# A change to a kernel

A Trainium2 kernel in raw Bass. Each change is traced through the code before it is run; then its result is given, and at the end why.

## The inputs

From the reference program:

~~~python
kernel_name = 'mk_sandwich_d1_jaxref_r8_809da3'
~~~

The reference program's inputs, by name, type and shape:

~~~text
L0_attn_x: float32 [16, 512, 128]
L0_attn_Wq: float32 [128, 128]
L0_attn_bq: float32 [128]
L0_attn_Wk: float32 [128, 128]
L0_attn_bk: float32 [128]
L0_attn_Wv: float32 [128, 128]
L0_ffn_wqkv: float32 [2, 128, 1536]
L0_ffn_q_scale: float32 [2, 64]
L0_ffn_k_scale: float32 [2, 64]
L0_ffn_wo: float32 [2, 512, 128]
L0_ffn_ln_g: float32 [2, 128]
L0_ffn_ln_b: float32 [2, 128]
L0_ffn_w1: float32 [2, 128, 682]
L0_ffn_b1: float32 [2, 682]
L0_ffn_w2: float32 [2, 341, 128]
L0_ffn_b2: float32 [2, 128]
~~~

## The kernel

This version passes the check below. Parts that the changes do not touch are left out, as marked.

~~~python
from contextlib import ExitStack
from itertools import count
import numpy as np
import concourse.bass as bass
from concourse import mybir
F32 = mybir.dt.float32
BF16 = mybir.dt.bfloat16
F32R = mybir.dt.float32r
I32 = mybir.dt.int32
ALU = mybir.AluOpType
ACT = mybir.ActivationFunctionType
AXX = mybir.AxisListType.X
P = 128
SEQS, SEQ, DIM = 16, 512, 128
TILES = SEQ // P
NT = SEQS * TILES
DEPTH, HEADS, DH, WIN = 2, 8, 64, 64
INNER = HEADS * DH
PAIRS = HEADS // 2
HID = DIM * 4 * 2 // 3
CH = 3
HC = (HID + CH) // CH
HL = HID - (CH - 1) * HC
# ... lines 24 to 36 left out
def shape_constants():
# ... lines 38 to 58 left out
    scale = np.power(base[None, :], power[:, None]).astype(np.float32)
    scale = np.concatenate([scale, scale], axis=-1)
# ... lines 61 to 78 left out
class Tile:
    def __init__(self, layer, batch, j):
        self.layer, self.batch, self.slot = layer, batch + j // TILES, j % TILES
        self.n = self.batch * TILES + self.slot
    def back(self, k):
        return Tile(self.layer, self.batch, self.slot - k)
    def there(self):
        return not isinstance(self.n, int) or 0 <= self.n < NT
    def at(self, n):
        return isinstance(self.n, int) and self.n == n
    def done(self, per=1):
        return (self.layer * NT + self.n + 1) * per
    def pair(self):
        return self.layer * (NT // 2) + self.batch * (TILES // 2) + self.slot // 2 + 1
    def x_bank(self):
        return 1 if self.layer and self.at(0) else 2
    def opens_pair(self):
        return self.slot % 2 == 0 and self.there()
# ... lines 97 to 104 left out
def seq_steps(eng, begun, lag, body, beside):
    for s in range(begun, FFN_HEAD):
        body(s, s)
    with eng.Fori(FFN_HEAD, SEQS) as s:
        body(s, None)
    for s in range(SEQS, SEQS + max(lag, TAIL)):
        if s < SEQS + lag:
            body(s, s)
        if s < SEQS + TAIL:
            beside(s - SEQS)
def on(n, back):
    return n is None or 0 <= n - back < SEQS
def past(n, back):
    return n is None or n - back >= 0
class Newton:
    def __init__(self, dve, nc, sem, base, v, half, y, tmp):
        self.dve, self.nc, self.sem, self.base = dve, nc, sem, base
        self.v, self.half, self.y, self.tmp = v, half, y, tmp
    def seed(self):
        v = self.nc.vector
        v.tensor_scalar(self.half, self.v, -0.5, None, ALU.mult).then_inc(self.sem, 1)
        v.tensor_scalar(self.tmp.bitcast(I32), self.v.bitcast(I32), 1, None, ALU.logical_shift_right).then_inc(self.sem, 1)
    def guess(self):
        self.dve.wait_ge(self.sem, self.base + 2)
        self.nc.vector.tensor_scalar(self.y.bitcast(I32), self.tmp.bitcast(I32), -1.0, RSQRT_SEED,
                                     ALU.mult, ALU.add).then_inc(self.sem, 1)
    def square(self, k):
        self.dve.wait_ge(self.sem, self.base + 3 + 3 * k)
        self.nc.vector.tensor_tensor(self.tmp, self.y, self.y, ALU.mult).then_inc(self.sem, 1)
    def times_v(self, k):
        self.dve.wait_ge(self.sem, self.base + 4 + 3 * k)
        self.nc.vector.tensor_tensor(self.tmp, self.tmp, self.half, ALU.mult).then_inc(self.sem, 1)
    def update(self, k):
        self.dve.wait_ge(self.sem, self.base + 5 + 3 * k)
        self.nc.vector.scalar_tensor_tensor(out=self.y, in0=self.tmp, scalar=1.5, in1=self.y,
                                            op0=ALU.add, op1=ALU.mult).then_inc(self.sem, 1)
    def whole(self):
# ... lines 142 to 147 left out
def build(nc, x, wr, br, wqkv, qks, wo, lgb, w1, b1, w2, ident, shift, decay, ret_cols, ident2, rot, mask, out):
    with ExitStack() as ctx:
        def sb(name, shape, dt=F32):
            return ctx.enter_context(nc.sbuf_tensor(name, shape, dt))
        def sem(name):
            return ctx.enter_context(nc.semaphore(name))
        x1 = sb("x1", [P, NT, DIM])
        xf = sb("xf", [P, NT, DIM])
# ... lines 156 to 165 left out
        eps_s = sb("eps_s", [P, 1])
        stats = sb("stats", [P, 3, TILES, 6])
        e_tmp = sb("e_tmp", [P, 6, NT])
# ... lines 169 to 174 stand in the diff
        r_nb = sb("r_nb", [P, 2, 3 * TILES, 2])
        var, std, nbias = (sb(n, [P, 2, 3 * TILES]) for n in ("var", "std", "nbias"))
        xn = sb("xn", [P, TILES, P])
# ... lines 178 to 210 left out
        w2_s = sb("w2_s", [HC, CH, P])
# ... lines 212 to 233 left out
        ps = ctx.enter_context(nc.psum_tensor("ps", [P, 8, 512], F32))
# ... lines 235 to 247 left out
        stream = sem("stream")
# ... lines 249 to 257 left out
        qk_ready, qkT_done, qkT_in = sem("qk_ready"), sem("qkT_done"), sem("qkT_in")
        s_done, smax_done, p_ready = sem("s_done"), sem("smax_done"), sem("p_ready")
        pT_done, pT_in, pv_done = sem("pT_done"), sem("pT_in"), sem("pv_done")
        rsum_ready, pn_ready, oT_in = sem("rsum_ready"), sem("pn_ready"), sem("oT_in")
        wo_done, x_attn = sem("wo_done"), sem("x_attn")
        h_st, h_step, mom_ready, mom_moved = sem("h_st"), sem("h_step"), sem("mom_ready"), sem("mom_moved")
# ... lines 264 to 269 stand in the diff
        w1_done, gelu_done, u_ready, w2_done = sem("w1_done"), sem("gelu_done"), sem("u_ready"), sem("w2_done")
        e_st, e_mv, e_var, e_root, e_scal, e_scaled, e_sum, stored = (sem(n) for n in (
            "e_st", "e_mv", "e_var", "e_root", "e_scal", "e_scaled", "e_sum", "stored"))
        N_CONSTS, N_TABLES, N_RET_W, N_ATTN_W, N_FFN_W = 3, 3, 3, 3, 4
        SETUPS = 17
        H_STEPS = 5
        PARTS = ((0, SEQS - 2), (SEQS - 2, SEQS))
# ... lines 277 to 282 stand in the diff
            return 1 if r < SEQS - 2 else 6
        def score_bank(r):
            return 5 if r < SEQS - 1 else 3
        def state_bank(r):
            return 6 if r < SEQS - 1 else 4
# ... lines 288 to 293 stand in the diff
        out_v = out.rearrange("(b t p) d -> b p t d", t=TILES, p=P)
        block = ctx.enter_context(nc.Block())
        @block.sync
        def _(sp):
            for s in range(SEQS):
                if s:
                    sp.wait_ge(x_in, 16 * s)
                nc.sync.dma_start(seq_rows(x1, s), x_v[s]).then_inc(x_in, 16)
# ... lines 302 to 308 left out
            for l in range(DEPTH):
                sp.wait_ge(stream, SEQS * l + 1)
                def fetch(t):
                    if t.opens_pair():
                        nc.sync.dma_start(xpair[:, t.slot // 2], xf[:, bass.ds(t.n, 2), :]).then_inc(xpair_in[t.slot // 2], 16)
                def step(t):
                    if t.there():
                        sp.wait_ge(v_in, t.done())
                        nc.sync.dma_start(vb[WIN:P, t.slot], va[0:WIN, t.slot]).then_inc(vb_in[t.slot], 16)
                        if t.slot < TILES - 1:
                            nc.sync.dma_start(vb[0:WIN, t.slot + 1], va[WIN:P, t.slot]).then_inc(vb_in[t.slot + 1], 16)
                        if t.at(2):
                            sp.wait_ge(stream, SEQS * l + 2)
                        fetch(t.back(-2))
                        if t.at(4):
# ... lines 324 to 333 stand in the diff
                (hT[:, :, 0:1], 0.0),
                (vb[0:WIN, 0], 0.0),
                (u[96:P, CH - 1, :], 1.0),
# ... lines 337 to 343 left out
                (eps_t[:, :], EPS),
                (minus_half[:, :], -0.5),
                (minus_half8[:, :], -0.5),
                (minus_one[:, :], -1.0),
# ... lines 348 to 357 left out
            def step(t, between=None):
                sums(t.back(1))
                scale(t.back(1))
                normalise_p(t.back(2), 0)
                if between:
                    between()
                normalise_p(t.back(2), 1)
            def sums(b):
                if b.there():
# ... lines 367 to 369 left out
                    nc.gpsimd.tensor_tensor(qk_sum[:, :, :], qk_c[:, :, :], qk_s[:, :, :], ALU.add).then_inc(summed, 1)
            def scale(b):
                if b.there():
                    pool.wait_ge(summed, b.done())
                    pool.wait_ge(rn_ready, b.done())
                    for w in range(2):
                        part = qk_sum[:, w, :].rearrange("p (h d) -> p h d", d=DH)
                        nc.gpsimd.tensor_tensor(part, part, rn[:, w * HEADS:(w + 1) * HEADS].unsqueeze(2).to_broadcast(
                            [P, HEADS, DH]), ALU.mult).then_inc(qk_ready, 1)
            def normalise_p(e, a):
                if e.there():
                    pool.wait_ge(rsum_ready, 2 * e.done() - 1 + a)
                    part = prob[:, a * PAIRS:(a + 1) * PAIRS, :]
                    nc.gpsimd.tensor_tensor(part, part, rsum[:, a * PAIRS:(a + 1) * PAIRS].unsqueeze(2).to_broadcast(
                        [P, PAIRS, P]), ALU.mult).then_inc(pn_ready, 1)
# ... lines 385 to 390 left out
            def roots(n):
# ... lines 392 to 395 left out
                nc.gpsimd.tensor_tensor(v, v, ret_c[:, 10:18], ALU.mult).then_inc(r_scaled, 1)
                pool.wait_ge(r_scaled, k)
                nc.gpsimd.tensor_tensor(v, v, ret_c[:, 2:10], ALU.add).then_inc(r_eps, 1)
                pool.wait_ge(r_eps, k)
                pool.wait_ge(on_ready, min(n - 4, SEQS))
                nc.gpsimd.tensor_tensor(r, v, minus_half8[:, :], ALU.pow).then_inc(r_root, 1)
                pool.wait_ge(r_root, k)
                nc.gpsimd.tensor_tensor(b, mean2, r, ALU.mult).then_inc(r_nm, 1)
                pool.wait_ge(r_nm, k)
                nc.gpsimd.tensor_tensor(b, b, minus_half8[:, :], ALU.mult).then_inc(scal_ready, 1)
            def ret(n):
# ... lines 407 to 411 left out
                if n < SEQS:
                    if n > 2:
                        pool.wait_ge(ret_w_done, n - 2)
                    affine(xn_r[n % 3], x1[:, n * TILES:(n + 1) * TILES, :], n, 0).then_inc(xn_ready, 1)
# ... lines 416 to 422 left out
            def last_norm(n):
                if 0 <= n - 5:
                    r = n - 5
                    affine(xf[:, r * TILES:(r + 1) * TILES, :], x1[:, r * TILES:(r + 1) * TILES, :], n, 1).then_inc(stream, 1)
            def add(n):
                if 0 <= n - 3 < SEQS:
                    r = n - 3
                    rows = x1[:, r * TILES:(r + 1) * TILES, :]
                    pool.wait_ge(on_ready, r + 1)
                    nc.gpsimd.tensor_tensor(rows, rows, on_s[:, :, :], ALU.add).then_inc(x1_ready, 1)
# ... lines 433 to 437 left out
            for n in range(RET_LAST):
# ... lines 439 to 444 left out
                elif n == SEQS + 2:
                    sums(Tile(0, 0, 1))
                    add(n - 1)
                    scale(Tile(0, 0, 1))
# ... lines 449 to 453 left out
                    add(n)
                    scale(Tile(0, 0, 2))
# ... lines 456 to 461 left out
                if n == SEQS + 3:
                    step(Tile(0, 0, 4))
            for l in range(DEPTH):
                tile_steps(pool, l, BEGUN[l], NT - 1, step)
                def ffn(s, n):
                    if on(n, 0):
# ... lines 468 to 487 stand in the diff
                    hs = hn[:, :, :].rearrange("p t (a d) -> p (t a) d", a=2)
                    def scalars(k):
# ... lines 490 to 493 left out
                    if n == FFN_HEAD - 1:
                        pool.wait_ge(norm_ready, 2 * l + 2)
                        if l + 1 < DEPTH:
                            split_wqkv(l + 2)
                    if past(n, 1):
                        pool.wait_ge(hnT_done, g)
                    nc.gpsimd.tensor_tensor(hs, xs, scalars(0), ALU.mult).then_inc(hn_scaled, 1)
                    pool.wait_ge(hn_scaled, g + 1)
                    nc.gpsimd.tensor_tensor(hs, hs, scalars(1), ALU.add).then_inc(hn_ready, 1)
                step(Tile(l, SEQS - 1, TILES - 1), between=lambda: ffn(0, 0))
                step(Tile(l, SEQS - 1, TILES))
                ffn(1, 1)
# ... lines 506 to 512 stand in the diff
            nc.scalar.dma_start(br_s[:, :], br).then_inc(ret_w_in, 16)
            nc.scalar.dma_start(id_f[:, :], ident).then_inc(consts_in, 16)
# ... lines 515 to 522 left out
            def load_ffn(l):
                nc.scalar.dma_start(w1_s[:, :], w1[l]).then_inc(ffn_w_in, 16)
                nc.scalar.dma_start(w2_s[:, :, :], w2[l]).then_inc(ffn_w_in, 16)
# ... lines 526 to 532 left out
            def exponentials(t, a):
# ... lines 534 to 536 left out
                for i in range(PAIRS):
                    j = a * PAIRS + i
                    last = nc.scalar.activation(prob[:, j, :], ps[:, 3 + a, i * P:(i + 1) * P], ACT.Exp,
                                                bias=smax[:, j:j + 1], accum_out=psum_p[:, j:j + 1])
# ... lines 541 to 553 left out
            def step(t):
                if t.at(4):
                    if t.layer:
                        act.wait_ge(stream, SEQS * (t.layer + 1))
                    load_ffn(t.layer)
                if t.back(1).there():
                    squares(t.back(1))
                evict(t)
                norms(t)
                exponents(t)
            def norms(t):
                if t.at(FOLD):
                    act.wait_ge(f_diff, t.layer + 1)
                    nc.scalar.activation(h_mom[:, 3, 0:n0, :].rearrange("p n a -> p (n a)"), h_diff[:, 0:2 * n0], ACT.Square,
                                         scale=(DIM / 8.0) ** 0.5).then_inc(f_sq, 1)
                if t.at(FOLD + 1):
                    act.wait_ge(f_read, t.layer + 1)
                    nc.scalar.activation(f_var[:, :, 1], f_d, ACT.Square, scale=(DIM / 16.0) ** 0.5).then_inc(f_sq2, 1)
                if t.at(FOLD + 2):
                    act.wait_ge(f_veps, t.layer + 1)
                    nc.scalar.activation(f_ln, f_root[:, :, 3], ACT.Ln).then_inc(f_lnd, 1)
                    act.wait_ge(f_lnd, t.layer + 1)
                    nc.scalar.activation(f_root[:, :, 1:3], f_ln.unsqueeze(2).to_broadcast([P, n0, 2]), ACT.Exp,
                                         scale=-0.5).then_inc(f_seed, 1)
# ... lines 578 to 594 left out
            def exponents(t):
# ... lines 596 to 609 left out
                if b.there():
# ... lines 611 to 613 left out
                    nc.scalar.activation(root[:, :, 1:3], ln_v[:, :].unsqueeze(2).to_broadcast([P, 16, 2]), ACT.Exp,
                                         scale=-0.5).then_inc(root_seed, 1)
# ... lines 616 to 619 left out
            def squared_diff(n):
# ... lines 621 to 624 left out
                nc.scalar.activation(r_st[:, n % 2, j, 4], r_diff[:, j], ACT.Square, scale=(DIM / 4.0) ** 0.5).then_inc(sq_ready, 1)
# ... lines 626 to 630 left out
            def ret(n):
# ... lines 632 to 639 left out
                if 0 <= n - 4 < SEQS:
# ... lines 641 to 644 left out
                    for i in range(TILES):
                        last = nc.scalar.activation(on_s[:, i, :], ps[:, ret_bank(r), i * P:(i + 1) * P], ACT.Identity,
                                                    bias=nbias[:, (n - 1) % 2, 2 * TILES + i:2 * TILES + i + 1],
                                                    scale=r_st[:, (n - 1) % 2, 2 * TILES + i, 1:2])
                    last.then_inc(on_ready, 1)
                if 0 <= n - 2 < SEQS:
                    r = n - 2
                    act.wait_ge(rv_done, r + 1)
                    nc.scalar.activation(v_r[r % 2], ps[:, 4, :], ACT.Copy, scale=ret_c[:, 0:1]).then_inc(rv_in, 1)
# ... lines 654 to 661 left out
                if n < ROOTS_FROM:
                    act.wait_ge(var_ready, n + 1)
                    nc.scalar.activation(std[:, n % 2, 0:2 * TILES], var[:, n % 2, 0:2 * TILES], ACT.Sqrt, bias=eps_s[:, 0:1],
                                         scale=1.0 / DIM)
                    nc.scalar.activation(std[:, n % 2, 2 * TILES:], var[:, n % 2, 2 * TILES:], ACT.Sqrt, bias=ret_c[:, 1:2],
                                         scale=1.0 / DIM).then_inc(std_ready, 1)
# ... lines 668 to 699 left out
            for l in range(DEPTH):
                tile_steps(act, l, BEGUN[l], NT + 1, step)
                def ffn(s, n):
                    g = l * SEQS + s
                    def gelu(c):
                        r = g - 2
                        act.wait_ge(w1_done, CH * r + c + 1)
                        rows = HC if c < CH - 1 else HL
                        if past(n, 3):
                            act.wait_ge(u_ready, CH * (r - 1) + c + 1)
                        nc.scalar.activation(gl[c][0:rows, :], ps[0:rows, W1_BANKS[c][1], :], ACT.Gelu,
                                             bias=b1_s[0:rows, 1, c:c + 1]).then_inc(gelu_done, 1)
                    if n == 3 and l + 1 < DEPTH:
                        act.wait_ge(x_attn, NT * (l + 1))
# ... lines 714 to 720 left out
                    if on(n, 1) and n != 2:
# ... lines 722 to 724 left out
                        for part, dst, src in ((slice(64, P), slice(0, 1), norm0[64:P, bass.ds(s - 1, 1)]),
                                               (slice(0, 64), slice(0, SEQ), ps[0:64, 1, :]),
                                               (slice(64, P), slice(1, SEQ + 1), ps[64:P, 1, :])):
                            if dst.stop == SEQ:
                                act.wait_ge(hnT_done, r + 1)
                            last = nc.scalar.activation(hnT[part, dst], src, ACT.Identity,
                                                        bias=lgb_s[part, 1:2], scale=lgb_s[part, 0:1])
                        last.then_inc(hnT_in, 1)
                    if on(n, 2):
                        gelu(1)
                    if on(n, 1):
                        r = g - 1
                        act.wait_ge(hnT_in, r + 1)
                        if past(n, 2):
                            act.wait_ge(w1_done, CH * r)
                        nc.scalar.activation(hnT_hl[:, 0, :].bitcast(F32R), hnT[:, 0:SEQ], ACT.Copy).then_inc(hnT_hi, 1)
                    if on(n, 2):
                        gelu(2)
                    if n == FFN_HEAD - 3 and l + 1 < DEPTH:
                        split_wqkv(l + 2)
                def whole(s, n):
# ... lines 746 to 757 stand in the diff
                            nc.scalar.preload_act_table_set("natural_log_exp_and_others")
                        step(Tile(l + 1, 0, k))
                evict(Tile(l, SEQS - 1, TILES + 1))
                act.wait_ge(ffn_w_in, 16 * N_FFN_W * (l + 1))
                nc.scalar.activation(w1_hl[:, 0, :].bitcast(F32R), w1_s[:, :], ACT.Copy).then_inc(w1_hi, 1)
                exponents(Tile(l, SEQS - 1, TILES + 1))
# ... lines 764 to 770 stand in the diff
            places = count()
            def take_wait():
                col = next(places) % WAITS
                nc.vector.memset(waited[:, col:col + 1], 0.0)
            def spread(src, st_sem, s):
                take_wait()
                for i in range(TILES):
                    nc.vector.bn_stats(stats[:, 0, i, :], src(i)).then_inc(st_sem, 1)
                dve.wait_ge(st_sem, TILES * (s + 1))
                take_wait()
                for i in range(TILES):
                    last = nc.vector.bn_aggr(mv[:, i, :], stats[:, 0, i, :])
                return last
            def moments_of(k, src):
                take_wait()
# ... lines 786 to 788 left out
            def fold(n):
# ... lines 790 to 797 left out
                nc.vector.tensor_reduce(out=r_st[:, m, j, 2:4], in_=halves[:, j, 1:3, :], axis=AXX, op=ALU.add).then_inc(sum_ready, 1)
            def variance(n):
# ... lines 800 to 802 left out
                nc.vector.tensor_reduce(out=var[:, m, j], in_=r_st[:, m, j, 3:5], axis=AXX, op=ALU.add).then_inc(var_ready, 1)
            def ret(n):
# ... lines 805 to 820 left out
                if 0 <= n - 2 < SEQS:
# ... lines 822 to 825 left out
                    nc.vector.tensor_tensor(s_r[:, :].rearrange("p (t i) -> p t i", t=TILES),
                                            ps[:, score_bank(r), :].rearrange("p (t i) -> p t i", t=TILES),
                                            decay_s[:, :].unsqueeze(1).to_broadcast([P, TILES, P]), ALU.mult).then_inc(decayed, 1)
                if n < ROOTS_FROM:
# ... lines 830 to 833 left out
                    if n > 6:
                        dve.wait_ge(stream, n - 6)
# ... lines 836 to 839 left out
                    nc.vector.tensor_reduce(out=r_nb[:, m, :, 0], in_=r_st[:, m, :, 0:3], axis=AXX, op=ALU.mult).then_inc(nb_step, 1)
                    dve.wait_ge(nb_step, n + 1)
                    nc.vector.tensor_reduce(out=nbias[:, m, :], in_=r_nb[:, m, :, :], axis=AXX, op=ALU.add).then_inc(scal_ready, 1)
                if 0 <= n - 2 < SEQS:
                    r = n - 2
                    for c in (1, 2):
# ... lines 846 to 849 left out
                        nc.vector.scalar_tensor_tensor(out=state[:, c, :], in0=state[:, c - 1, :], scalar=GAMMA ** float(P),
                                                       in1=ps[:, state_bank(r), c * P:(c + 1) * P], op0=ALU.mult,
                                                       op1=ALU.add).then_inc(state_step if c == 1 else state_in, 1)
            def prepare():
                dve.wait_ge(ret_w_in, 16 * N_RET_W)
                nc.vector.tensor_reduce(out=w_sum[:, :], in_=wr_s[:, :, :], axis=AXX, op=ALU.add).then_inc(w_prep, 1)
# ... lines 856 to 881 left out
            def fold_rows(l):
                dve.wait_ge(h_st, NT * l + n0)
# ... lines 884 to 888 left out
                nc.vector.tensor_reduce(out=several(slice(0, 3, 2), 0, n0), in_=st[:, :, 1:3, :], axis=AXX, op=ALU.add).then_inc(f_sum, 1)
            def spread_of_halves(l):
                dve.wait_ge(f_sum, l + 1)
                dve.wait_ge(f_sq, l + 1)
                nc.vector.tensor_reduce(out=flat(1, 0, n0), in_=several(slice(2, 4), 0, n0), axis=AXX, op=ALU.add).then_inc(mom_ready, 1)
# ... lines 894 to 901 left out
            def variance_of_rows(l):
                dve.wait_ge(f_sq2, l + 1)
                nc.vector.tensor_reduce(out=f_d, in_=f_var, axis=AXX, op=ALU.add).then_inc(f_v, 1)
# ... lines 905 to 928 left out
            def last_join(l):
                a, b = n0, NT
                total, diff, var = (e_tmp[:, i, a:b] for i in range(3))
# ... lines 932 to 937 left out
            def last_roots(l, k):
                a, b, own = n0, NT, H_STEPS * l
                total, diff, var, half, y, tmp = (e_tmp[:, i, a:b] for i in range(6))
# ... lines 941 to 968 left out
            def statistics(w):
                dve.wait_ge(x_attn, w.done())
                take_wait()
                nc.vector.bn_stats(h_stats[:, w.n, 0, :], xf[:, w.n, 0:64])
                nc.vector.bn_stats(h_stats[:, w.n, 1, :], xf[:, w.n, 64:P]).then_inc(h_st, 1)
            def step(t, front=True, rest=True):
# ... lines 975 to 996 left out
                if front:
# ... lines 998 to 1007 left out
                    if b.there():
                        nc.vector.tensor_reduce(out=ss[:, :, 0], in_=sq[:, :].rearrange("p (h d) -> p h d", d=DH),
                                                axis=AXX, op=ALU.add).then_inc(ss_raw, 1)
# ... lines 1011 to 1013 left out
                    if b.there():
                        rotate(qk_c, 0, slice(1, 2), 0, 0, DH).then_inc(rotated, 1)
# ... lines 1016 to 1034 left out
                if b.there():
                    dve.wait_ge(root_seed, b.done())
                    nc.vector.tensor_reduce(out=step_s[:, :, 0], in_=root[:, :, 1:5], axis=AXX, op=ALU.mult).then_inc(step_t, 1)
                if b.there():
                    dve.wait_ge(step_t, b.done())
                    nc.vector.tensor_reduce(out=root[:, :, 0], in_=step_s[:, :, :], axis=AXX, op=ALU.add).then_inc(step_done, 1)
                if b.there():
# ... lines 1042 to 1044 left out
                    nc.vector.tensor_reduce(out=rn[:, :], in_=root[:, :, 0:2], axis=AXX, op=ALU.mult).then_inc(rn_ready, 1)
# ... lines 1046 to 1048 left out
                if o.there():
# ... lines 1050 to 1054 left out
                    nc.vector.tensor_tensor(xf[:, o.n, :], xf[:, o.n, :], ps[:, 2, 2 * P:3 * P], ALU.add).then_inc(x_attn, 1)
# ... lines 1056 to 1073 left out
            for l in range(DEPTH):
                tile_steps(dve, l, BEGUN[l], NT + 1, step)
                def ffn(s, n):
# ... lines 1077 to 1081 left out
                    if on(n, 1) and n != 2:
                        split_hn(g)
                    if on(n, 2):
                        r = g - 2
                        for c in range(CH):
# ... lines 1087 to 1090 left out
                            dve.wait_ge(gelu_done, CH * r + c + 1)
                            if past(n, 3):
                                dve.wait_ge(w2_done, CH * (r - 1) + c + 1)
                            rows = HC if c < CH - 1 else HL
# ... lines 1095 to 1118 stand in the diff
                        dve.wait_ge(hnT_lo, g)
                    for part, dst, src in ((slice(64, P), slice(0, 1), norm0[64:P, s:s + 1]),
                                           (slice(0, 64), slice(0, SEQ), ps[0:64, 1, :]),
                                           (slice(64, P), slice(1, SEQ + 1), ps[64:P, 1, :])):
                        if dst.stop == SEQ:
                            dve.wait_ge(hnT_done, g + 1)
                        last = nc.vector.tensor_scalar(hnT[part, dst], src, lgb_s[part, 0:1], lgb_s[part, 1:2], ALU.mult, ALU.add)
# ... lines 1126 to 1130 left out
                def add_last(l):
                    n = NT - 1
                    dve.wait_ge(wo_done, NT * (l + 1))
                    nc.vector.tensor_tensor(xf[:, n, :], xf[:, n, :], ps[:, 2, 2 * P:3 * P], ALU.add).then_inc(x_attn, 1)
                late = [Tile(l, SEQS - 1, TILES + k) for k in (1, 2, 3, 4)]
                step(late[0], rest=False)
# ... lines 1137 to 1151 left out
        def _(pe):
# ... lines 1153 to 1155 left out
            mm = nc.tensor.matmul
# ... lines 1157 to 1178 left out
            def ret(n):
                if 0 <= n - 2 < SEQS:
# ... lines 1181 to 1187 left out
                    mm(ps[:, 3, :], wz[:, 0, :], xT, start=True, stop=True).then_inc(z_done, 1)
# ... lines 1189 to 1254 left out
            def step(t, front=True, rest=True, behind_values=None, between=None):
# ... lines 1256 to 1258 left out
                if front and t.at(1):
                    pe.wait_ge(wqkv_lo, t.layer + 1)
                if t.at(1):
                    pe.wait_ge(wqkv_lo, t.layer + 1)
# ... lines 1263 to 1267 left out
                    if t.layer:
                        pe.wait_ge(gelu_done, CH * SEQS * t.layer)
                        pe.wait_ge(u_ready, CH * SEQS * t.layer)
# ... lines 1271 to 1285 left out
                def scores():
# ... lines 1287 to 1289 left out
                    if d.there():
                        pe.wait_ge(qkT_in, d.done(2))
                        rows = [slice(par * DH, (par + 1) * DH) for par in range(2)]
                        for par, r in enumerate(rows):
# ... lines 1294 to 1297 left out
                            else:
                                mm(ps[:, 3 + par, :], id2_b[r, :], mask_b[r, 512:1024], start=True, stop=False,
                                   skip_group_check=True)
                        for i in range(PAIRS):
                            for half in range(2):
# ... lines 1303 to 1305 left out
                                for par, r in enumerate(rows):
                                    last = mm(ps[half * WIN:(half + 1) * WIN, 3 + par, (i + 1) * P - (hi - lo):(i + 1) * P],
# ... lines 1308 to 1311 left out
                if front and b.there():
                    pe.wait_ge(hT_lo, b.pair())
                    if b.back(1).there():
                        pe.wait_ge(rotated, b.back(1).done())
                    for w in range(2):
                        project(w).then_inc(qk_done, 1)
                if not rest:
                    return
                if t.at(4) and t.layer:
                    pe.wait_ge(stream, SEQS * (t.layer + 1))
                if o.there():
                    pe.wait_ge(pT_in, o.done(2))
                    pe.wait_ge(vb_in[o.slot], (16 if o.slot == 0 else 32) * (o.layer * SEQS + o.batch + 1))
                    if o.back(1).there():
                        pe.wait_ge(oT_in, o.back(1).done())
                    for i in range(HEADS):
                        j, par = i % 2 * PAIRS + i // 2, i % 2
                        for half, values in enumerate((vb, va)):
                            q = slice(half * WIN, (half + 1) * WIN)
                            last = mm(ps[par * DH:(par + 1) * DH, 7, i // 2 * P + q.start:i // 2 * P + q.stop],
                                      values[:, o.slot, i, :], pT[:, j, q], start=True, stop=True)
                    last.then_inc(pv_done, 1)
                if behind_values:
                    behind_values()
                if t.at(2) and not t.layer:
                    pe.wait_ge(decayed, SEQS - 1)
                    pe.wait_ge(state_in, SEQS - 1)
                    pe.wait_ge(xnT_in, SEQS)
                if d.there():
                    for w in range(2):
# ... lines 1342 to 1347 left out
                if b.there():
                    if b.back(4).there():
                        pe.wait_ge(x_attn, b.back(4).done())
                    elif b.back(1).there():
# ... lines 1352 to 1354 left out
                if t.opens_pair():
                    if t.back(1).there():
                        pe.wait_ge(v_in, t.back(1).done())
                    if t.at(0) and t.layer:
                        pe.wait_ge(hnT_in, SEQS * t.layer)
                    pe.wait_ge(xpair_in[t.slot // 2], 16 * (t.layer * SEQS + t.batch + 1))
# ... lines 1361 to 1389 left out
            for l in range(DEPTH):
                tile_steps(pe, l, BEGUN[l], NT + 1, step)
                def parts(s, n):
                    g = l * SEQS + s
                    def w1_product(c):
                        r = g - 2
                        rows = HC if c < CH - 1 else HL
                        if c == 0:
                            pe.wait_ge(hnT_lo, r + 1)
                        if past(n, 3):
                            pe.wait_ge(u_ready, CH * (r - 1) + c + 1)
                        for h in range(2):
                            cols = slice(h * HID + c * HC, h * HID + c * HC + rows)
                            for w_part, x_part in ((0, 0), (0, 1), (1, 0)):
                                last = mm(ps[0:rows, W1_BANKS[c][h], :], w1_hl[:, w_part, cols].bitcast(F32R),
                                          hnT_hl[:, x_part, :].bitcast(F32R), start=(w_part + x_part == 0), stop=(w_part == 1))
                        last.then_inc(w1_done, 1)
                    def transpose_hn():
                        r = g - 1
                        pe.wait_ge(hn_ready, r + 1)
                        if past(n, 2):
# ... lines 1411 to 1413 left out
                        last.then_inc(hnT_done, 1)
                    def w2_product(chunks):
                        r = g - 3
# ... lines 1417 to 1423 stand in the diff
                def ffn(s, n):
                    g = l * SEQS + s
                    w1_product, transpose_hn, w2_product = parts(s, n)
                    if on(n, 2):
                        w1_product(0)
                    if on(n, 1) and n != 3:
                        transpose_hn()
                    if n in (4, 8):
                        pe.wait_ge(stream, SEQS + g - 3)
# ... lines 1433 to 1436 left out
                    if on(n, 2):
                        w1_product(1)
                        w1_product(2)
                    if on(n, 3):
                        r = g - 3
                        if n == 4:
# ... lines 1443 to 1448 stand in the diff
                t65, t66, t67 = (Tile(l, SEQS - 1, TILES + k) for k in (1, 2, 3))
                t_hn = [parts(s, s)[1] for s in (1, 2, 3)]
                product = parts(2, 2)[0]
                def first_hn():
                    pe.wait_ge(rotated, NT * (l + 1))
# ... lines 1454 to 1458 left out
                step(t65, behind_values=first_hn)
                step(t66, behind_values=t_hn[1], between=first_product)
                step(t67, between=lambda: product(1))
                t_hn[2]()
                pe.wait_ge(x_attn, NT * (l + 1))
                product(2)
                parts(3, 3)[2](range(CH - 1))
                seq_steps(pe, 3, 3, ffn, lambda k: step(Tile(l + 1, 0, k)) if l + 1 < DEPTH else None)
# ... lines 1467 to 1498 left out
~~~

## The check

Each version is built for the chip and then run in the instruction-level simulator with its race detector on. The run must end, and the outputs must be finite and agree with the reference within bounds. A version can fail by a data race, a semaphore race, a deadlock, NaN or inf, wrong values, a read of memory that it has not written, or a refusal by the build. The simulator fills memory that was never written with NaN and refuses most reads of bytes that still belong to an earlier tile.

## Change 1, to the kernel above

~~~diff
--- before.py
+++ after.py
@@ -169,6 +169,7 @@
         minus_half8 = sb("minus_half8", [P, 2 * TILES])
         eps_t, minus_half, minus_one = (sb(n, [P, TILES]) for n in ("eps_t", "minus_half", "minus_one"))
         e_v, e_nm, e_rstd, e_nb = (sb(n, [P, TILES]) for n in ("e_v", "e_nm", "e_rstd", "e_nb"))
+        l_rstd, l_nb = (sb(n, [P, TILES]) for n in ("l_rstd", "l_nb"))
         mv = sb("mv", [P, TILES, 2])
         r_st = sb("r_st", [P, 2, 3 * TILES, 5])
         r_diff = sb("r_diff", [P, 3 * TILES])
@@ -264,6 +265,7 @@
         f_newt, norm_own, norm_moved, norm_ready = sem("f_newt"), sem("norm_own"), sem("norm_moved"), sem("norm_ready")
         f_const, f_diff, f_sum, f_sq, f_read, f_sq2, f_v, f_veps, f_lnd, f_seed, f_y, mom_read = (sem(n) for n in (
             "f_const", "f_diff", "f_sum", "f_sq", "f_read", "f_sq2", "f_v", "f_veps", "f_lnd", "f_seed", "f_y", "mom_read"))
+        late_sum, late_scaled = sem("late_sum"), sem("late_scaled")
         w1_hi, w1_lo, hn_scaled = sem("w1_hi"), sem("w1_lo"), sem("hn_scaled")
         hn_ready, hnT_done, hnT_in = sem("hn_ready"), sem("hnT_done"), sem("hnT_in")
         hnT_hi, hnT_lo = sem("hnT_hi"), sem("hnT_lo")
@@ -277,6 +279,8 @@
         MOVE_AT = ((2, 3 * P), (7, 0))
         W1_BANKS = ((3, 4), (5, 6), (0, 2))
         FOLD = NT - 3
+        def w2_bank(n):
+            return 3 if n == SEQS + 2 else 7
         def ret_bank(r):
             return 7 if r % 2 or r > SEQS - 6 else 0
         def xn_bank(r):
@@ -288,6 +292,8 @@
         def kinds(n):
             return slice(0 if n < SEQS else TILES, TILES if n < 3 else 3 * TILES)
         last_in_0 = max(r for r in range(SEQS) if ret_bank(r) == 0)
+        def end_scalars(r):
+            return (l_rstd, l_nb) if isinstance(r, int) and r == SEQS - 1 else (e_rstd, e_nb)
         def seq_rows(t, s):
             return t[:, bass.ds(s * TILES, TILES), :]
         x_v = x.rearrange("(b t p) d -> b p t d", t=TILES, p=P)
@@ -324,10 +330,17 @@
                             sp.wait_ge(stream, SEQS * (l + 1))
                 fetch(Tile(l, 0, 0))
                 tile_steps(sp, l, 0, NT, step)
-            for s in range(SEQS):
+            last = SEQS - 1
+            for s in range(last - 1):
                 sp.wait_ge(e_sum, s + 1)
                 nc.sync.dma_start(out_v[s], seq_rows(x1, s)).then_inc(stored, 16)
-            sp.wait_ge(stored, 16 * SEQS)
+            sp.wait_ge(late_sum, 1)
+            nc.sync.dma_start(out_v[last - 1], seq_rows(x1, last - 1)).then_inc(stored, 16)
+            sp.wait_ge(e_sum, last)
+            nc.sync.dma_start(out_v[last][:, 0:2, :], x1[:, last * TILES:last * TILES + 2, :]).then_inc(stored, 16)
+            sp.wait_ge(late_sum, 2)
+            nc.sync.dma_start(out_v[last][:, 2:TILES, :], x1[:, last * TILES + 2:NT, :]).then_inc(stored, 16)
+            sp.wait_ge(stored, 16 * (SEQS + 1))
         @block.gpsimd
         def _(pool):
             for i, (part, value) in enumerate((
@@ -468,20 +481,34 @@
                         normalise(s, n)
                     if l + 1 == DEPTH:
                         if on(n, 6):
-                            r = s - 6
-                            pool.wait_ge(e_scaled, r + 1)
-                            nc.gpsimd.tensor_tensor(seq_rows(x1, r), seq_rows(x1, r), seq_rows(xf, r), ALU.add).then_inc(e_sum, 1)
-                        if on(n, 4):
-                            r = s - 4
-                            pool.wait_ge(e_mv, r + 1)
-                            nc.gpsimd.tensor_tensor(e_v[:, :], mv[:, :, 1], eps_t[:, :], ALU.add)
-                            nc.gpsimd.tensor_tensor(e_nm[:, :], mv[:, :, 0], minus_one[:, :], ALU.mult).then_inc(e_var, 1)
-                            pool.wait_ge(e_var, r + 1)
-                            if past(n, 5):
-                                pool.wait_ge(e_scaled, r)
-                            nc.gpsimd.tensor_tensor(e_rstd[:, :], e_v[:, :], minus_half[:, :], ALU.pow).then_inc(e_root, 1)
-                            pool.wait_ge(e_root, r + 1)
-                            nc.gpsimd.tensor_tensor(e_nb[:, :], e_nm[:, :], e_rstd[:, :], ALU.mult).then_inc(e_scal, 1)
+                            total(s - 6)
+                        if n is None or n <= SEQS:
+                            if on(n, 4):
+                                root_of(s - 4, past(n, 5))
+                        elif n == SEQS + 1:
+                            root_of(s - 4, True)
+                            total(s - 5)
+                        else:
+                            total(s - 5)
+                            root_of(s - 4, True)
+                            root_of(s - 3, False)
+                            pool.wait_ge(e_scaled, SEQS)
+                            rows = slice(NT - TILES, NT - 2)
+                            nc.gpsimd.tensor_tensor(x1[:, rows, :], x1[:, rows, :], xf[:, rows, :], ALU.add).then_inc(e_sum, 1)
+                def total(r):
+                    pool.wait_ge(e_scaled, r + 1)
+                    nc.gpsimd.tensor_tensor(seq_rows(x1, r), seq_rows(x1, r), seq_rows(xf, r), ALU.add).then_inc(e_sum, 1)
+                def root_of(r, again):
+                    pool.wait_ge(e_mv, r + 1)
+                    rstd, nb = end_scalars(r)
+                    nc.gpsimd.tensor_tensor(e_v[:, :], mv[:, :, 1], eps_t[:, :], ALU.add)
+                    nc.gpsimd.tensor_tensor(e_nm[:, :], mv[:, :, 0], minus_one[:, :], ALU.mult).then_inc(e_var, 1)
+                    pool.wait_ge(e_var, r + 1)
+                    if again:
+                        pool.wait_ge(e_scaled, r)
+                    nc.gpsimd.tensor_tensor(rstd[:, :], e_v[:, :], minus_half[:, :], ALU.pow).then_inc(e_root, 1)
+                    pool.wait_ge(e_root, r + 1)
+                    nc.gpsimd.tensor_tensor(nb[:, :], e_nm[:, :], rstd[:, :], ALU.mult).then_inc(e_scal, 1)
                 def normalise(s, n):
                     g = l * SEQS + s
                     xs = seq_rows(xf, s).rearrange("p t (a d) -> p (t a) d", a=2)
@@ -506,7 +533,7 @@
                 pool.wait_ge(w1_hi, l + 1)
                 nc.gpsimd.tensor_tensor(w1_hl[:, 1, :].bitcast(F32R), w1_s[:, :], w1_hl[:, 0, :], ALU.subtract).then_inc(w1_lo, 1)
                 step(Tile(l, SEQS - 1, TILES + 1))
-                seq_steps(pool, 2, 6 if l + 1 == DEPTH else 3, ffn, lambda k: step(Tile(l + 1, 0, k)) if l + 1 < DEPTH else None)
+                seq_steps(pool, 2, 3, ffn, lambda k: step(Tile(l + 1, 0, k)) if l + 1 < DEPTH else None)
         @block.scalar
         def _(act):
             nc.scalar.dma_start(wr_s[:, :, :], wr).then_inc(ret_w_in, 16)
@@ -746,12 +773,17 @@
                     if n is None or n < SEQS + 2:
                         ffn(s, n)
                     if l + 1 == DEPTH and on(n, 5):
-                        r = s - 5
-                        act.wait_ge(e_scal, r + 1)
-                        for i in range(TILES):
-                            rows = xf[:, r * TILES + i, :]
-                            last = nc.scalar.activation(rows, rows, ACT.Identity, bias=e_nb[:, i:i + 1], scale=e_rstd[:, i:i + 1])
-                        last.then_inc(e_scaled, 1)
+                        rows_scaled(s - 5, TILES)
+                    if l + 1 == DEPTH and n == SEQS + 2:
+                        rows_scaled(s - 4, TILES)
+                        rows_scaled(s - 3, 2)
+                def rows_scaled(r, tiles):
+                    act.wait_ge(e_scal, r + 1)
+                    rstd, nb = end_scalars(r)
+                    for i in range(tiles):
+                        rows = xf[:, r * TILES + i, :]
+                        last = nc.scalar.activation(rows, rows, ACT.Identity, bias=nb[:, i:i + 1], scale=rstd[:, i:i + 1])
+                    last.then_inc(e_scaled, 1)
                 def beside(k):
                     if l + 1 < DEPTH:
                         if k == 1:
@@ -764,7 +796,7 @@
                 evict(Tile(l, SEQS - 1, TILES + 2))
                 exponents(Tile(l, SEQS - 1, TILES + 2))
                 nc.scalar.preload_act_table_set("gelu_and_others")
-                seq_steps(act, 2, 5 if l + 1 == DEPTH else 2, whole, beside)
+                seq_steps(act, 2, 3 if l + 1 == DEPTH else 2, whole, beside)
         @block.vector
         def _(dve):
             dve.wait_ge(setup_done, SETUPS)
@@ -1095,24 +1127,41 @@
                             nc.vector.scalar_tensor_tensor(
                                 out=u[0:rows, c, :], in0=ps[0:rows, W1_BANKS[c][0], :], scalar=b1_s[0:rows, 0, c:c + 1],
                                 in1=gl[c][0:rows, :], op0=ALU.add, op1=ALU.mult).then_inc(u_ready, 1)
-                    if l + 1 == DEPTH and on(n, 4):
-                        r = s - 4
-                        dve.wait_ge(stream, SEQS + g - 3)
-                        if past(n, 5):
-                            take_wait()
-                            dve.wait_ge(e_scal, r)
-                        spread(lambda i: xf[:, r * TILES + i, :], e_st, r).then_inc(e_mv, 1)
+                    if l + 1 == DEPTH and on(n, 4) and (n is None or n <= SEQS):
+                        end_moments(s - 4, past(n, 5))
                     if on(n, 3):
                         r = g - 3
                         dve.wait_ge(w2_done, CH * (r + 1))
                         nc.vector.tensor_tensor(seq_rows(xf, s - 3), seq_rows(xf, s - 3),
-                                                ps[:, 7, :].rearrange("p (t d) -> p t d", t=TILES), ALU.add).then_inc(stream, 1)
+                                                ps[:, w2_bank(n), :].rearrange("p (t d) -> p t d", t=TILES), ALU.add).then_inc(stream, 1)
+                    if l + 1 == DEPTH and n in range(SEQS, SEQS + 3):
+                        end_moments(s - 3, True)
+                    if l + 1 == DEPTH and n == SEQS + 3:
+                        end_rows()
                     if n == 3:
                         last_moments(l)
                     if 4 <= (n or 0) < 8:
                         last_roots(l, n - 4)
                     if n == FFN_HEAD - 2 and l + 1 < DEPTH:
                         rotation(l + 1)
+                def end_moments(r, again):
+                    dve.wait_ge(stream, SEQS * DEPTH + r + 1)
+                    if again:
+                        take_wait()
+                        dve.wait_ge(e_var, r)
+                    spread(lambda i: xf[:, r * TILES + i, :], e_st, r).then_inc(e_mv, 1)
+                def end_rows():
+                    r = SEQS - 2
+                    dve.wait_ge(e_scaled, r + 1)
+                    nc.vector.tensor_tensor(seq_rows(x1, r), seq_rows(x1, r), seq_rows(xf, r), ALU.add).then_inc(late_sum, 1)
+                    dve.wait_ge(e_scal, SEQS)
+                    for i in range(2, TILES):
+                        rows = xf[:, NT - TILES + i, :]
+                        last = nc.vector.tensor_scalar(rows, rows, l_rstd[:, i:i + 1], l_nb[:, i:i + 1], ALU.mult, ALU.add)
+                    last.then_inc(late_scaled, 1)
+                    dve.wait_ge(late_scaled, 1)
+                    rows = slice(NT - 2, NT)
+                    nc.vector.tensor_tensor(x1[:, rows, :], x1[:, rows, :], xf[:, rows, :], ALU.add).then_inc(late_sum, 1)
                 def evict_hn(s):
                     g = l * SEQS + s
                     if s:
@@ -1417,7 +1466,7 @@
                         for c in chunks:
                             pe.wait_ge(u_ready, CH * r + c + 1)
                             for i in range(TILES):
-                                last = mm(ps[:, 7, i * P:(i + 1) * P], u[0:HC, c, i * P:(i + 1) * P], w2_s[:, c, :],
+                                last = mm(ps[:, w2_bank(n), i * P:(i + 1) * P], u[0:HC, c, i * P:(i + 1) * P], w2_s[:, c, :],
                                           start=(c == 0 and i == 0), stop=(c == CH - 1), skip_group_check=True)
                             last.then_inc(w2_done, 1)
                     return w1_product, transpose_hn, w2_product
@@ -1443,6 +1492,8 @@
                             pe.wait_ge(mom_read, l + 1)
                         elif n == 8:
                             pe.wait_ge(norm_ready, 2 * l + 2)
+                        elif n == SEQS + 2:
+                            pe.wait_ge(u_ready, CH * r + 2)
                         elif n != 3:
                             pe.wait_ge(stream, SEQS + r)
                         w2_product((CH - 1,) if n == 3 else range(CH))
~~~

### Trace

1. Hunks in order.
   - New SBUF `l_rstd`, `l_nb` ([P, 4] F32, 16 bytes per partition each).
   - New semaphores `late_sum`, `late_scaled`.
   - `w2_bank(n)`: bank 3 at `n == SEQS + 2`, else 7.
   - `end_scalars(r)`: the new pair for r = 15.
   - SP: stores for s = 0..13 on `e_sum`, 14 on `late_sum` 1, then sequence 15 in two halves on `e_sum` 15 and `late_sum` 2. The final wait is 16 * 17.
   - Pool: `total`, `root_of`, a reordered tail, lag 6 to 3.
   - ACT: `rows_scaled`, tail work at n = 18, lag 5 to 3.
   - DVE: `end_moments` moved after the `stream` add in the tail, its wait changed from `e_scal` to `e_var`, and new `end_rows` at n = 19.
   - PE: the last w2 product goes to bank 3 behind `u_ready`, CH * r + 2.

2. Stores. Fourteen whole stores, one for sequence 14 and two halves give 17 increments of 16, so `16 * (SEQS + 1)` is reachable. The halves cover tile rows 0:2 and 2:4, and `last * TILES + 2` = 62 up to NT = 64 is in bounds. The scheme needs `e_sum` to be exactly s + 1 once x1 of sequence s is final, for s up to 13, and 15 after the first half of sequence 15. The Pool code must supply that.

3. Pool steady state. `on(n, 6)` leads to `total(s - 6)`. In the Fori, n is None, and s = 15 gives total(9) and root_of(11). `e_sum` is then 10, because totals 0..9 are done.

4. Pool tail, with lag 3, so n = 16, 17, 18.
   - n = 16: `on(16, 6)` is true (10), so total(10) runs and `e_sum` is 11. `n <= SEQS` gives root_of(12).
   - n = 17: `on(17, 6)` is true (11), so total(11) runs and `e_sum` is 12. The `elif` arm runs root_of(13) and `total(s - 5)` = total(12), so `e_sum` is 13.
   - n = 18: is the leading `if on(n, 6)` false here? `0 <= n - back < SEQS` is 0 <= 12 < 16, which is true. So `total(s - 6)` = total(12) runs a second time and `e_sum` becomes 14. The else arm runs total(13), giving 15, then root_of(14), root_of(15) and the first half of sequence 15, giving 16.

5. Consequence of the repeat. `total(r)` is `tensor_tensor(seq_rows(x1, r), seq_rows(x1, r), seq_rows(xf, r), ALU.add)`, so x1 of sequence 12 receives xf twice. Its only wait, `e_scaled` >= 13, was already met for the first call. Meanwhile SP passes `sp.wait_ge(e_sum, 13)` after the first total(12) and starts reading x1 of sequence 12. Nothing makes Pool wait on `stored`. The DMA read and the second Pool write of rows 48..51 are therefore unordered.

6. The count is also shifted. SP's wait for s = 13 is `e_sum` >= 14, which the duplicate total(12) meets, so the store of sequence 13 reads x1 while total(13) writes it. `sp.wait_ge(e_sum, last)` = 15 is met by total(13) as well. `late_sum` 1 does not cover Pool's add to the first half of sequence 15, since DVE gets there from `e_scaled` 15. That store may also read unfinished rows. Is any of this closed by a later line? The intervening `late_sum` waits come from DVE work on sequences 14 and 15, after the sequence 13 store was issued, so no.

7. ACT tail. `on(n, 5)` gives r = 11, 12, 13 at n = 16, 17, 18. Then n = 18 adds `rows_scaled(14, 4)` and `rows_scaled(15, 2)`. `e_scaled` reaches 16 with no repeat, because `on(n, 5)` stops at 13 and the additions start at 14. This agrees with Pool's waits: total(12) needs 13, and root_of(14) needs 14.

8. DVE tail. `on(n, 4)` with `n <= SEQS` gives moments up to 12 at n = 16. The second block gives r = 13, 14, 15 at n = 16, 17, 18. No repeat occurs. `dve.wait_ge(e_var, r)` frees `mv`, since Pool's two readers of `mv` are the instructions up to the `e_var` increment. `end_rows` needs n = 19. DVE's `seq_steps` call is left out, but the old `on(n, 4)` needed n = 19 for r = 15 too.

9. Cycle check at the end. DVE moments(14) waits `e_var` 14 from root_of(13) at Pool n = 17, which needs `e_scaled` 13 from ACT n = 17. That rests on `e_scal` 13 from root_of(12). Moments(15) waits `e_var` 15 from root_of(14), which needs `e_scaled` 14, from ACT n = 18 on `e_scal` 14 (root_of(13)). No loop appears, so the faulty stretch is reached and does not hang.

10. `l_rstd` and `l_nb` are written by Pool in root_of(15) before `e_scal` 16. ACT waits `r + 1` = 16 and DVE waits `e_scal, SEQS`, so both read written bytes. ACT scales tile rows 0 and 1 and DVE rows 2 and 3, which are disjoint. The operands are [P, 1] F32 scalars in SBUF, as `tensor_scalar` allows.

11. Bank 3. In the last layer PE waits `u_ready` 3r + 2, which covers DVE's c = 0 read of bank 3. DVE reads `w2_bank(n)` after all `w2_done`. In layer 0, n = 18 also uses bank 3, and the next layer's `scores()` writes bank 3, while the printed `stream` wait stands only at `t.at(4)`. Whether an earlier wait orders these depends on left-out lines of PE's and DVE's `step`, so it stays open and carries no verdict.

12. Weighing. The second total(12) is certain on every schedule. It produces wrong sums for sequence 12, but before outputs are compared, its write meets the store of the same rows already released by `e_sum` 13. The early store of sequence 13 is the same kind of fault. The forecast is a data race on x1 between Pool's add and SP's output DMA, with wrong values behind it.

Verdict before the run: it fails with a data race (chance of passing: 3 in 100).

### Result

The version failed with a data race.

~~~text
PsumBankConflict: PSUM bank conflict (core 0): PE WRITE(ps) and the earlier DVE READ(ps) both use PSUM bank 3, partitions 0-31, and nothing orders them: the earlier instruction is DVE instruction #1710 and engine PE is only synchronized with DVE instructions through #1709.
Prior Instruction I-4777 : DVE TensorTensor wait:S[w2_done]>=48 out=[dt.float32@xf_set+7680:[[8192, 128], [1, 512]]] in=[dt.float32@xf_set+7680:[[8192, 128], [1, 512]], dt.float32@ps_set+1536:[[4096, 128], [1, 512]]] op=AluOpType.add  update:S[stream]++1
Current Instruction I-8082 :  PE Matmult wait:S[qkT_in]>=130 out=[dt.float32@ps_set+1536:[[4096, 128], [1, 512]]] in=[dt.bfloat16@mask_b_set:[[1024, 128], [1, 512]], dt.bfloat16@id_b_set:[[128, 128], [1, 128]]] start_tensor_calc=True stop_tensor_calc=False tile_size=(128, 128) tile_position=(0, 0) 
~~~

## Trying a fix

Step 11 of the trace left this conflict open. The read waits w2_done >= 48, which is CH * 16, and touches xf+7680, tile 60: the layer 0 add at n = 18, from bank 3. The PE write waits qkT_in >= 130, the layer 1 tile 0 scores mask. PE knows DVE only through #1709, and the add is #1710. The change set it off by making `w2_bank` ignore the layer. A repair must keep bank 3 to the last layer, where no scores follow, and give layer 0 its `stream` wait for bank 7 again; an added wait before `scores()` would instead tie layer 1 to this add. Separately, steps 4 to 6 hold: Pool repeats total(12) at n = 18, so that call must be skipped.

~~~diff
--- before.py
+++ after.py
@@ -280,6 +280,6 @@
         W1_BANKS = ((3, 4), (5, 6), (0, 2))
         FOLD = NT - 3
-        def w2_bank(n):
-            return 3 if n == SEQS + 2 else 7
+        def w2_bank(l, n):
+            return 3 if l + 1 == DEPTH and n == SEQS + 2 else 7
         def ret_bank(r):
             return 7 if r % 2 or r > SEQS - 6 else 0
@@ -481,5 +481,5 @@
                         normalise(s, n)
                     if l + 1 == DEPTH:
-                        if on(n, 6):
+                        if on(n, 6) and n != SEQS + 2:
                             total(s - 6)
                         if n is None or n <= SEQS:
@@ -1134,5 +1134,5 @@
                         dve.wait_ge(w2_done, CH * (r + 1))
                         nc.vector.tensor_tensor(seq_rows(xf, s - 3), seq_rows(xf, s - 3),
-                                                ps[:, w2_bank(n), :].rearrange("p (t d) -> p t d", t=TILES), ALU.add).then_inc(stream, 1)
+                                                ps[:, w2_bank(l, n), :].rearrange("p (t d) -> p t d", t=TILES), ALU.add).then_inc(stream, 1)
                     if l + 1 == DEPTH and n in range(SEQS, SEQS + 3):
                         end_moments(s - 3, True)
@@ -1467,5 +1467,5 @@
                             pe.wait_ge(u_ready, CH * r + c + 1)
                             for i in range(TILES):
-                                last = mm(ps[:, w2_bank(n), i * P:(i + 1) * P], u[0:HC, c, i * P:(i + 1) * P], w2_s[:, c, :],
+                                last = mm(ps[:, w2_bank(l, n), i * P:(i + 1) * P], u[0:HC, c, i * P:(i + 1) * P], w2_s[:, c, :],
                                           start=(c == 0 and i == 0), stop=(c == CH - 1), skip_group_check=True)
                             last.then_inc(w2_done, 1)
@@ -1493,5 +1493,5 @@
                         elif n == 8:
                             pe.wait_ge(norm_ready, 2 * l + 2)
-                        elif n == SEQS + 2:
+                        elif n == SEQS + 2 and l + 1 == DEPTH:
                             pe.wait_ge(u_ready, CH * r + 2)
                         elif n != 3:
~~~

Layer 0 returns to bank 7 behind `stream`, so its last add no longer meets the scores in bank 3. Pool then totals 10, 11, 12 and 13 once each, so `e_sum` is 14 before the half of sequence 15 and 15 after it, as SP expects. The remaining risk is the new tail: `e_var` now frees `mv` before `e_nb` is done, and DVE's left-out call must reach n = 19. The printed counts close, which favours a pass. Chance of passing: 85 in 100.

The patched version failed with a data race.

~~~text
RaceCondition: Single-core race (core 0)
WRITE(e_nm) without proper synchronization with prior op READ(e_nm) which is Pool instruction #960, but this WRITE is only synchronized with Pool instructions through #959.
Prior Instruction I-1145 :  PL TensorTensor wait:S[e_root]>=R[Pool_tmp_1134] out=[dt.float32@e_nb_set:[[4, 128], [1, 4]]] in=[dt.float32@e_nm_set:[[4, 128], [1, 4]], dt.float32@e_rstd_set:[[4, 128], [1, 4]]] op=AluOpType.mult  update:S[e_scal]++1
Current Instruction I-1152 :  PL TensorTensor out=[dt.float32@e_nm_set:[[4, 128], [1, 4]]] in=[dt.float32@mv_set:[[8, 128], [2, 4]], dt.float32@minus_one_set:[[4, 128], [1, 4]]] op=AluOpType.mult  update:S[e_var]++1
~~~

### A second try, on top of the first

The bank 3 conflict is gone, and a second fault that it hid now shows: a race on `e_nm`. Pool's `e_nb` multiply, #960, reads `e_nm` and raises `e_scal`. The next `root_of` rewrites `e_nm`, but Pool is synchronized only through #959, the `pow` behind its `e_root` wait. Before the change DVE's `dve.wait_ge(e_scal, r)` preceded each `e_mv`, so Pool's `e_mv` wait covered that multiply. The change put `e_var` there, which rises before the multiply and frees only `mv`. Pool must wait `e_scal` >= r before its writes, also at r = 15, where `again` is False. That wait also orders the rewrite of `e_rstd`, which the multiply reads too. It belongs in Pool, because DVE can then keep its early release on `e_var`.

~~~diff
--- before.py
+++ after.py
@@ -502,4 +502,6 @@
                     pool.wait_ge(e_mv, r + 1)
                     rstd, nb = end_scalars(r)
+                    if again or r:
+                        pool.wait_ge(e_scal, r)
                     nc.gpsimd.tensor_tensor(e_v[:, :], mv[:, :, 1], eps_t[:, :], ALU.add)
                     nc.gpsimd.tensor_tensor(e_nm[:, :], mv[:, :, 0], minus_one[:, :], ALU.mult).then_inc(e_var, 1)
~~~

After r calls `e_scal` stands at r, and Pool raised every count itself, so the wait cannot deadlock. In the Fori `again` is True, so no register value is tested; only r = 0 skips the wait. `e_v` was already covered by `e_root`, and `stats` by `e_mv` through `e_var`. The message concerns an early pair of calls, so the new tail may still hide a fault, though its counts and `e_scaled` waits close on paper. Chance of passing: 86 in 100.

The patched version passed the check.

The pass confirms the three mends together, none of them alone; nothing was run on a chip. The patch cures the `e_nm` race, but makes the `e_v` add wait for the multiply too; a wait just before the `e_nm` write would do. Layer 0 gives up bank 3. "A repair must keep bank 3 to the last layer" is too strong: by the printed code, ordering the scores behind `stream` 32 would also serve. "An early pair of calls" is false: Pool's own `hn_scaled` wait covers calls up to n = 15, so the unordered write is root_of(12).

## Why change 1 failed

The rule that decides the first fault is in the message and the Trainium skill's PSUM page: two engines on one bank and quadrant need ordering. By that page an overlap on a chip raises a collision error and corrupts the read, and an early write would destroy the w2 product (not run). Before the change the w2 reader used bank 7, and `pe.wait_ge(stream, SEQS * (t.layer + 1))` at `t.at(4)` stood ahead of the value matmuls that write that bank; that none of layer 1 is issued before `t.at(4)` rests on the left-out definition of `o`.

The second fault's rule is that a semaphore raised by a compute instruction frees what that engine's compute instructions read up to its increment, and no operand of a later instruction.

The trace in hindsight. The outcome was right, but the verdict rested on another cause. Step 11 found the hazard reported first, then left it open for left-out lines; the message settles it.

Steps 4 to 6 recount correctly. The repeated `total(12)` is a real fault by the code, though not run to; the patched version removes it with `and n != SEQS + 2`. Step 12 ranks it as the fault met first, but the bank conflict comes at the start of layer 1 and the x1 tail at its end.

Step 8 rightly says that `e_var` frees `mv`, but does not ask what else the old `e_scal` wait ordered. That missed the race on `e_nm`.

Step 9's "which needs `e_scaled` 13" holds for the `pow` of `root_of(13)`, but not for `e_var` 14, which the chain is about: that increment precedes the `e_scaled` wait in `root_of(13)`, and Pool has needed only 12 by then.

To carry over. When a PSUM result moves to another bank in the last trip of a loop that each layer runs, check every layer that reaches that trip, and check that the next layer's first writer of the new bank is ordered after the new reader. When a wait moves to an earlier semaphore, list every buffer that the old one ordered, those of the signalling engine itself included.
